# A change to a kernel

A Trainium2 kernel in raw Bass. Each change is traced through the code before it is run; then its result is given, and at the end why.

## The inputs

From the reference program:

~~~python
kernel_name = 'mk_conv_preact_d1_conv_nchw96_1ca507'
_drawn_inputs = setup_inputs
def setup_inputs(seed: int = 0):
    np.random.seed(seed)
    _w = jnp.asarray
    def _rec_inputs():
        import jax
        import jax.numpy as jnp
        _gk = jax.random.key(seed)
        x = -0.0001476 + 0.9999 * jax.random.normal(jax.random.fold_in(_gk, 1), (8, 96, 224, 224), jnp.float32)
        return x
    x = _rec_inputs()
    def _L0_conv_setup():
        import jax, jax.numpy as jnp
        import numpy as np
        WT_LEVELS = 3
        def haar2d(x):
            a = x[:, :, 0::2, 0::2]
            b = x[:, :, 0::2, 1::2]
            c = x[:, :, 1::2, 0::2]
            d = x[:, :, 1::2, 1::2]
            ll = (a + b + c + d) * 0.5
            lh = (a - b + c - d) * 0.5
            hl = (a + b - c - d) * 0.5
            hh = (a - b - c + d) * 0.5
            return jnp.stack([ll, lh, hl, hh], axis=2)
        def ihaar2d(co):
            ll, lh, hl, hh = (co[:, :, 0], co[:, :, 1], co[:, :, 2], co[:, :, 3])
            a = (ll + lh + hl + hh) * 0.5
            b = (ll - lh + hl - hh) * 0.5
            c = (ll + lh - hl - hh) * 0.5
            d = (ll - lh - hl + hh) * 0.5
            B, C, h, w = ll.shape
            top = jnp.stack([a, b], axis=-1).reshape(B, C, h, 2 * w)
            bot = jnp.stack([c, d], axis=-1).reshape(B, C, h, 2 * w)
            return jnp.stack([top, bot], axis=3).reshape(B, C, 2 * h, 2 * w)
        def dwconv(x, w):
            return jax.lax.conv_general_dilated(x, w, (1, 1), 'SAME', dimension_numbers=('NCHW', 'OIHW', 'NCHW'), feature_group_count=x.shape[1])
        key = jax.random.key(seed)
        ks = jax.random.split(key, 5)
        B, C, H, W, K, L = (8, 96, 224, 224, 5, WT_LEVELS)
        x = jax.random.normal(ks[0], (B, C, H, W), jnp.float32)
        base_w = jax.random.normal(ks[1], (C, 1, K, K), jnp.float32) * 0.1
        base_b = jax.random.normal(ks[2], (C,), jnp.float32) * 0.01
        base_scale = jnp.ones((1, C, 1, 1), jnp.float32)
        wconv_w = jax.random.normal(ks[3], (L, 4 * C, 1, K, K), jnp.float32) * 0.1
        wscale = jnp.full((L, 1, 4 * C, 1, 1), 0.1, jnp.float32)
        return {'x': x, 'base_w': base_w, 'base_b': base_b, 'base_scale': base_scale, 'wconv_w': wconv_w, 'wscale': wscale}
    _L0_conv_all = _L0_conv_setup()
    _L0_conv_in = {k: v for k, v in _L0_conv_all.items() if k in ('base_w', 'base_b', 'base_scale', 'wconv_w', 'wscale', )}
    del _L0_conv_all
    return {
        "x": x,
        "L0_conv_base_w": _L0_conv_in["base_w"],
        "L0_conv_base_b": _L0_conv_in["base_b"],
        "L0_conv_base_scale": _L0_conv_in["base_scale"],
        "L0_conv_wconv_w": _L0_conv_in["wconv_w"],
        "L0_conv_wscale": _L0_conv_in["wscale"],
    }
def setup_inputs(seed=0):
    import zlib
    import numpy as np
    out = dict(_drawn_inputs(seed))
    spreads = {'L0_conv_base_scale': (1.0, 0.2), 'L0_conv_wscale': (0.10000000149011612, 0.6)}
    factors = {'L0_conv_base_b': 6.488}
    for name, (base, spread) in spreads.items():
        noise = np.random.default_rng([zlib.crc32(name.encode()), seed]).standard_normal(out[name].shape)
        drawn = base * np.exp(spread * noise) if base else spread * noise
        out[name] = jnp.asarray(drawn.astype(out[name].dtype))
    for name, factor in factors.items():
        out[name] = (out[name] * factor).astype(out[name].dtype)
    return out
~~~

## The kernel

This version passes the check below.

~~~python
from contextlib import ExitStack
import concourse.bass as bass
from concourse import mybir
def build(nc, x, base_w, base_b, base_scale, wconv_w, wscale, ident_c, avg_c, mask_c, out):
    f32 = mybir.dt.float32
    f16 = mybir.dt.float16
    ALU = mybir.AluOpType
    ACT = mybir.ActivationFunctionType
    B, C, H, W = x.shape
    GC = 3
    G = C // GC
    RC, CC = 8, 16
    KS = 5
    REACH = 4
    WIN_R, WIN_C = RC + 2 * REACH, CC + 2 * REACH
    PATCH = 2 * KS
    PAD_R, PAD_C = RC - 2, CC - 2
    TAB_R, TAB_C = PATCH + 2 * PAD_R, PATCH + 2 * PAD_C
    LV = 3
    S_X, S_W = 4.0, 256.0
    HALVES = 2
    IMG = B // HALVES
    PITCH = 32
    CR = H // RC
    NB = W // CC
    HB = NB // 2
    HC = W // 2
    ROW = RC * W
    UNITS = 6
    SLOTS = 6
    AHEAD = 2
    TURNS = C // SLOTS
    EPS = 1e-5
    CELL = LV * 2 * SLOTS
    Q4 = 4 * HC
    MEAN_UNIT, VAR_UNIT = 2, 3
    MEAN_AT, VAR_AT = 508, 510
    ctx = ExitStack()
    with ctx:
        def sb(name, shape, dt=f32):
            return ctx.enter_context(nc.sbuf_tensor(name, shape, dt))
        def sem(name):
            return ctx.enter_context(nc.semaphore(name))
        X = sb("X", [128, SLOTS, HALVES, ROW])
        XN = sb("XN", [128, 2, HALVES, ROW])
        RS = sb("RS", [128, ROW // 2])
        D1 = sb("D1", [128, HALVES, Q4])
        D1p = sb("D1p", [128, 2 * Q4])
        B1 = sb("B1", [128, 2 * Q4])
        RS2 = sb("RS2", [128, Q4])
        D2 = sb("D2", [128, Q4 // 2])
        D2p = sb("D2p", [64, Q4])
        B2 = sb("B2", [128, 4, RC, CC])
        XH = sb("XH", [128, HALVES, NB, 130], f16)
        XL = sb("XL", [128, HALVES, NB, 130], f16)
        XH1 = sb("XH1", [128, HB, 130], f16)
        XL1 = sb("XL1", [128, HB, 130], f16)
        XH2 = sb("XH2", [128, 4, 66], f16)
        XL2 = sb("XL2", [128, 4, 66], f16)
        TL = sb("TL", [128, WIN_R, WIN_C, LV, 2, SLOTS], f16)
        TW = sb("TW", [128, 2, LV, 2, WIN_R, WIN_C], f16)
        N2q = sb("N2q", [64, Q4])
        N2m = sb("N2m", [128, Q4 // 2])
        N1r = sb("N1r", [128, 2 * Q4])
        N1m = sb("N1m", [128, HALVES, Q4])
        ident = sb("ident", [128, 128])
        avg = sb("avg", [128, 128])
        mask = sb("mask", [128, 1])
        bias = sb("bias", [128, C])
        ST = sb("ST", [128, HALVES, GC * 4, 6])
        MV = sb("MV", [128, HALVES, 2])
        GM = sb("GM", [128, HALVES])
        SQ = sb("SQ", [128, 4, HALVES])
        RG = sb("RG", [128, HALVES])
        spare = sb("spare", [128, 1])
        ZT = sb("ZT", [PATCH * PATCH, 4, TURNS, LV, 2, SLOTS], f16)
        O = [[ctx.enter_context(nc.psum_tensor(f"O{p}{b}", [128, 512], f32)) for b in range(2)] for p in range(2)]
        S = [[ctx.enter_context(nc.psum_tensor(f"S{p}{b}", [128, 512], f32)) for b in range(2)] for p in range(2)]
        xn_flat = XN[:, :, :, :].rearrange("p a h n -> p (a h n)")
        off = [0]
        def carve(n):
            off[0] += n
            return xn_flat[0:C, off[0] - n:off[0]]
        WCf, AAf, HHf = carve(LV * 4 * 25), carve(LV * 4 * 25), carve(LV * 4 * 25)
        BWf, WSf, BSf, ZZf = carve(25), carve(LV * 4), carve(1), carve(LV * 4 * PATCH * PATCH)
        zero_n = TURNS * 4 * TAB_R * TAB_C * CELL // 128 // 2
        zeros = xn_flat[:, off[0] + 1:off[0] + 1 + zero_n // 2].bitcast(f16)
        table = nc.dram_tensor("table", [TURNS, 4, TAB_R, TAB_C, CELL], f16, kind="Internal")
        consts_in = sem("consts_in")
        weights_in = sem("weights_in")
        cleared = sem("cleared")
        zeros_ready = sem("zeros_ready")
        pads_clear = sem("pads_clear")
        table_zero = sem("table_zero")
        table_first = sem("table_first")
        table_rest = sem("table_rest")
        chain = sem("chain")
        z_ready = sem("z_ready")
        z_turned = sem("z_turned")
        z_high = sem("z_high")
        z_low = sem("z_low")
        x_in = [sem(f"x_in{s}") for s in range(SLOTS)]
        stored = [sem(f"stored{s}") for s in range(SLOTS)]
        tl_in = sem("tl_in")
        tw_done = sem("tw_done")
        mv_ready = sem("mv_ready")
        vq_ready = sem("vq_ready")
        xn_done = sem("xn_done")
        d1_done = sem("d1_done")
        rs_done = sem("rs_done")
        d1p_in = sem("d1p_in")
        b1_done = sem("b1_done")
        d2_done = sem("d2_done")
        d2p_in = sem("d2p_in")
        b2_done = sem("b2_done")
        turned = sem("turned")
        high = sem("high")
        low = sem("low")
        mm_done = sem("mm_done")
        fin = sem("fin")
        n2q_done = sem("n2q_done")
        rs2_done = sem("rs2_done")
        stat_step = sem("stat_step")
        root_done = sem("root_done")
        var_first = sem("var_first")
        stat_mm = sem("stat_mm")
        n1r_evac = sem("n1r_evac")
        n2m_in = sem("n2m_in")
        n1r_done = sem("n1r_done")
        n1m_in = sem("n1m_in")
        xadd_done = sem("xadd_done")
        block = ctx.enter_context(nc.Block())
        def wait(eng, s, per_channel, i, k, const=0):
            v = i * (per_channel * SLOTS) + (per_channel * k + const)
            if not isinstance(v, int) or v > 0:
                eng.wait_ge(s, v)
        def count(per_channel, i, k, const=0):
            return i * (per_channel * SLOTS) + (per_channel * k + const)
        XDMA = 16 * B
        TLDMA = 16 * RC * 2
        def first_of(i, k):
            return isinstance(i, int) and i == 0 and k == 0
        def past_end(i, k):
            return isinstance(i, int) and i * SLOTS + k >= C
        @block.sync
        def _(sp):
            def held(value):
                return value if isinstance(value, int) else sp.compute_val(value)
            def held_address(elements, size):
                at = held(elements)
                held(at * size)
                return at
            def wait_held(s, value):
                if not isinstance(value, int) or value > 0:
                    sp.wait_ge(s, value)
            def plane(t, b, at):
                return bass.AP(t.tensor, at + b * C * H * W, [[ROW, CR], [1, ROW]])
            def load_x(i, k):
                s = k % SLOTS
                at = held_address((i * SLOTS + k) * (H * W), 4)
                before = held(count(0, 0, 0, (i + k // SLOTS) * XDMA))
                wait_held(stored[s], before)
                for b in range(B):
                    h, bb = b // IMG, b % IMG
                    sp.dma_start(X[PITCH * bb:PITCH * bb + CR, s, h, :], plane(x, b, at)).then_inc(x_in[s], 16)
            def store_x(i, k):
                s = k % SLOTS
                at = held_address((i * SLOTS + k) * (H * W), 4)
                full = held(count(1, i, k, 1))
                wait_held(xadd_done, full)
                for b in range(B):
                    h, bb = b // IMG, b % IMG
                    sp.dma_start(plane(out, b, at), X[PITCH * bb:PITCH * bb + CR, s, h, :]).then_inc(stored[s], 16)
            def load_matrices(i, t, rows=range(RC)):
                corner = PAD_R * TAB_C * CELL
                at = held_address((i + t) * (4 * TAB_R * TAB_C * CELL) + corner, 2)
                packed = held(count(1, i + t, 0))
                wait_held(tw_done, packed)
                for r in rows:
                    for pc in range(2):
                        fixed = ((2 * (r % 2) + pc) * TAB_R - 2 * (r // 2)) * TAB_C * CELL
                        src = bass.AP(table, at + fixed, [[2 * CELL, CC // 2], [TAB_C * CELL, WIN_R],
                                                          [1, WIN_C * CELL]])
                        dst = TL[CC * r + pc:CC * r + CC:2, :, :, :, :, :]
                        sp.dma_start(dst.rearrange("p r c l a s -> p r (c l a s)"), src).then_inc(tl_in, 16)
            def d1_move(i, k):
                v, w = held(count(1, i, k, 1)), held(count(1, i, k))
                wait_held(d1_done, v)
                wait_held(b1_done, w)
                wait_held(d2_done, w)
                for h in range(HALVES):
                    sp.dma_start(D1p[64 * h:64 * h + 64, :], D1[:, h, :]).then_inc(d1p_in, 16)
            def d2_move(i, k):
                v, w = held(count(1, i, k, 1)), held(count(1, i, k))
                wait_held(d2_done, v)
                wait_held(b2_done, w)
                sp.dma_start(D2p[:, :], D2[:, :]).then_inc(d2p_in, 16)
            def n2_move(i, k):
                v, w = held(count(1, i, k, 1)), held(count(1, i, k))
                wait_held(n2q_done, v)
                wait_held(n1r_done, w)
                sp.dma_start(N2m[:, :], N2q[:, :]).then_inc(n2m_in, 16)
            def n1_move(i, k):
                v, w = held(count(1, i, k, 1)), held(count(1, i, k))
                wait_held(n1r_done, v)
                wait_held(xadd_done, w)
                for h in range(HALVES):
                    sp.dma_start(N1m[:, h, :], N1r[64 * h:64 * h + 64, :]).then_inc(n1m_in, 16)
            sp.dma_start(WCf.rearrange("c (l n) -> c l n", l=LV),
                         wconv_w.rearrange("l (c s) a b -> c l (s a b)", s=4)).then_inc(weights_in, 16)
            sp.dma_start(BWf, base_w.rearrange("c a b -> c (a b)")).then_inc(weights_in, 16)
            sp.dma_start(WSf.rearrange("c (l n) -> c l n", l=LV),
                         wscale.rearrange("l (c s) -> c l s", s=4)).then_inc(weights_in, 16)
            sp.dma_start(BSf, base_scale.rearrange("(c o) -> c o", o=1)).then_inc(weights_in, 16)
            sp.dma_start(ident[:, :], ident_c).then_inc(consts_in, 16)
            sp.dma_start(avg[:, :], avg_c).then_inc(consts_in, 16)
            sp.dma_start(mask[:, :], mask_c).then_inc(consts_in, 16)
            sp.dma_start(bias[:, :], base_b.partition_broadcast(128)).then_inc(consts_in, 16)
            sp.wait_ge(cleared, 3)
            for k in range(GC):
                load_x(0, k)
            flat = table.ap().rearrange("g q r c n -> (g q r c n)").rearrange("(a p n) -> a p n", a=2, p=128)
            sp.wait_ge(zeros_ready, 1)
            for a in range(2):
                sp.dma_start(flat[a], zeros).then_inc(table_zero, 16)
            load_x(0, GC)
            sp.wait_ge(table_zero, 32)
            sp.wait_ge(z_low, LV)
            def write_table(turns, s):
                for t in turns:
                    for q in range(4):
                        stored_q = 2 * (q // 2) + 1 - q % 2
                        dst = table.ap()[t, stored_q, PAD_R:PAD_R + PATCH, PAD_C:PAD_C + PATCH, :]
                        sp.dma_start(dst, ZT[:, q, t, :, :, :].rearrange("p l a s -> p (l a s)")).then_inc(s, 16)
            write_table([0], table_first)
            sp.wait_ge(table_first, 16 * 4)
            load_matrices(0, 0)
            d1_move(0, 0)
            d2_move(0, 0)
            def turn(i):
                for k in range(SLOTS):
                    if not first_of(i, k):
                        n1_move(i, k - 1)
                    if not past_end(i, k + 4):
                        load_x(i, k + 4)
                    if not past_end(i, k + 1):
                        d1_move(i, k + 1)
                    matrices = k == SLOTS - 2 and not past_end(i + 1, 0)
                    if matrices:
                        sp.wait_ge(table_rest, 16 * 4 * (TURNS - 1))
                        load_matrices(i, 1, range(0, RC // 2))
                    n2_move(i, k)
                    if not past_end(i, k + 1):
                        d2_move(i, k + 1)
                    if matrices:
                        load_matrices(i, 1, range(RC // 2, RC))
                    if not first_of(i, k):
                        store_x(i, k - 1)
                    if isinstance(i, int) and i == 0 and 0 < k < 4:
                        write_table(range(1 + 5 * (k - 1), 1 + 5 * k), table_rest)
            turn(0)
            with sp.Fori(1, TURNS - 1) as i:
                turn(i)
            turn(TURNS - 1)
            n1_move(TURNS, -1)
            store_x(TURNS, -1)
            for s in range(SLOTS):
                sp.wait_ge(stored[s], TURNS * XDMA)
        @block.gpsimd
        def _(pool):
            nc.gpsimd.memset(X[:, 4:6, :, :], 0.0).then_inc(cleared, 1)
            def d1_sum(i, k):
                wait(pool, xn_done, 1, i, k, 1)
                wait(pool, d1p_in, 32, i, k)
                for h in range(HALVES):
                    if h == 0:
                        wait(pool, d1_done, 1, i, k)
                    else:
                        wait(pool, rs_done, 3, i, k, 2)
                    v = XN[:, k % 2, h, :].rearrange("p (jr two c) -> p jr two c", two=2, c=CC)
                    nc.gpsimd.tensor_tensor(RS[:, :].rearrange("p (jr c) -> p jr c", c=CC), v[:, :, 0, :],
                                            v[:, :, 1, :], ALU.add).then_inc(rs_done, 1)
                    wait(pool, rs_done, 3, i, k, 2 * h + 1)
                    t = RS[:, :].rearrange("p (j r q two) -> p r j q two", j=NB, r=4, two=2)
                    o = D1[:, h, :].rearrange("p (r j q) -> p r j q", r=4, q=CC // 2)[:, :, :, ::-1]
                    nc.gpsimd.tensor_tensor(o, t[:, :, :, :, 0], t[:, :, :, :, 1],
                                            ALU.add).then_inc(d1_done if h else rs_done, 1)
            def d2_sum(i, k):
                wait(pool, d1p_in, 32, i, k, 32)
                wait(pool, d2p_in, 16, i, k)
                v = D1p[:, :].rearrange("p (r two c) -> p r two c", two=2, c=HC)
                nc.gpsimd.tensor_tensor(RS2[:, :].rearrange("p (r c) -> p r c", r=4), v[:, :, 0, :], v[:, :, 1, :],
                                        ALU.add).then_inc(rs2_done, 1)
                wait(pool, rs2_done, 1, i, k, 1)
                t = RS2[:, :].rearrange("p (n two) -> p n two", two=2)
                nc.gpsimd.tensor_tensor(D2[:, :], t[:, :, 0], t[:, :, 1], ALU.add).then_inc(d2_done, 1)
            def up(v, cols):
                return v.rearrange("p (r c o) -> p r c o", r=4, o=1).to_broadcast([128, 4, cols, 2])
            def n1_add(i, k):
                wait(pool, n2m_in, 16, i, k, 16)
                wait(pool, n1r_evac, 1, i, k, 1)
                v = N1r[:, :].rearrange("p (r two c d) -> p r two c d", two=2, c=HC // 2, d=2)
                for a in range(2):
                    op = nc.gpsimd.tensor_tensor(v[:, :, a, :, :], v[:, :, a, :, :], up(N2m[:, :], HC // 2), ALU.add)
                op.then_inc(n1r_done, 1)
            def x_add(i, k):
                wait(pool, n1m_in, 32, i, k, 32)
                wait(pool, fin, 4, i, k, 4)
                for h in range(HALVES):
                    v = X[:, k % SLOTS, h, :].rearrange("p (r two c d) -> p r two c d", two=2, c=HC, d=2)
                    for a in range(2):
                        op = nc.gpsimd.tensor_tensor(v[:, :, a, :, :], v[:, :, a, :, :], up(N1m[:, h, :], HC), ALU.add)
                op.then_inc(xadd_done, 1)
            d1_sum(0, 0)
            d2_sum(0, 0)
            def turn(i):
                for k in range(SLOTS):
                    if not first_of(i, k):
                        n1_add(i, k - 1)
                    if not past_end(i, k + 1):
                        d1_sum(i, k + 1)
                    if not first_of(i, k):
                        x_add(i, k - 1)
                    if not past_end(i, k + 1):
                        d2_sum(i, k + 1)
            turn(0)
            with pool.Fori(1, TURNS - 1) as i:
                turn(i)
            turn(TURNS - 1)
            n1_add(TURNS, -1)
            x_add(TURNS, -1)
        def split_dst(u, hi):
            if u < 4:
                h, c = u // 2, u % 2
                return (XH if hi else XL)[:, h, HB * c:HB * c + HB, 1:129]
            if u == 4:
                return (XH2 if hi else XL2)[:, :, 1:65]
            return (XH1 if hi else XL1)[:, :, 1:129]
        def banks(u):
            return [(0, 2), (2, 4)] if u == 4 else [(0, 4), (4, 7)]
        def rows_of(u):
            return 64 if u == 4 else 128
        def split_wait(eng, u, i, k):
            last = (2, 2, 4, 4, 5, 6)[u] - UNITS
            wait(eng, mm_done, UNITS, i, k, last)
        @block.scalar
        def _(act):
            nc.scalar.memzero(X[:, 2:4, :, :]).then_inc(cleared, 1)
            for lv in range(LV):
                act.wait_ge(z_turned, lv + 1)
                src = S[lv // 2][lv % 2][0:PATCH * PATCH, 0:4 * C].rearrange("p (t s) -> p t s", s=SLOTS)
                dst = ZT[:, :, :, lv, 0, :].rearrange("p q t s -> p (q t) s")
                nc.scalar.activation(dst, src, ACT.Copy).then_inc(z_high, 1)
            def high_part(i, k, u):
                split_wait(act, u, i, k)
                for b, (j0, j1) in enumerate(banks(u)):
                    wait(act, turned, 2 * UNITS, i, k, 2 * u + b + 1)
                    src = S[u % 2][b][:, 0:(j1 - j0) * 128].rearrange("p (j m) -> p j m", m=128)[:, :, 0:rows_of(u)]
                    nc.scalar.activation(split_dst(u, True)[:, j0:j1, :], src, ACT.Copy).then_inc(high, 1)
            def pack(i, k, lv):
                if lv == 0:
                    act.wait_ge(tl_in, (i + k // SLOTS + 1) * TLDMA)
                    wait(act, mm_done, UNITS, i, k - 1)
                src = TL[:, :, :, lv, :, k % SLOTS].rearrange("p r c a -> p a (r c)")
                dst = TW[:, k % 2, lv, :, :, :].rearrange("p a r c -> p a (r c)")
                op = nc.scalar.activation(dst, src, ACT.Copy)
                if lv == LV - 1:
                    op.then_inc(tw_done, 1)
            def b1_copy(i, k):
                wait(act, d1p_in, 32, i, k, 32)
                wait(act, turned, 2 * UNITS, i, k - 1, 2 * UNITS)
                src = D1p[:, :].rearrange("p (r j c) -> p r j c", r=RC, c=CC)
                dst = B1[:, :].rearrange("p (j r c) -> p r j c", r=RC, c=CC)[:, :, :, ::-1]
                nc.scalar.activation(dst, src, ACT.Copy).then_inc(b1_done, 1)
            def b2_copy(i, k):
                wait(act, d2p_in, 16, i, k, 16)
                wait(act, turned, 2 * UNITS, i, k - 1, 2 * UNITS - 2)
                v = D2p[:, :].rearrange("p (r c) -> p r c", r=RC)
                src = v[:, :, 0:48].rearrange("p r (j c) -> p r j c", c=CC)
                dst = B2[0:64, 0:3, :, :].rearrange("p j r c -> p r j c")[:, :, :, ::-1]
                nc.scalar.activation(dst, src, ACT.Copy)
                nc.scalar.activation(B2[0:64, 3, :, 8:16][:, :, ::-1], v[:, :, 48:56], ACT.Copy).then_inc(b2_done, 1)
            def n2_evac(i, k):
                wait(act, mm_done, UNITS, i, k, 5)
                wait(act, n2m_in, 16, i, k)
                for b in range(2):
                    op = nc.scalar.activation(N2q[:, b * 224:b * 224 + 224], O[0][b][0:64, 0:224], ACT.Copy,
                                              scale=0.25 / (4 * S_X * S_W))
                op.then_inc(n2q_done, 1)
            def n1_evac(i, k):
                wait(act, mm_done, UNITS, i, k, 6)
                wait(act, n1m_in, 32, i, k)
                for b in range(2):
                    op = nc.scalar.activation(N1r[:, b * Q4:b * Q4 + Q4], O[1][b][:, 0:Q4], ACT.Identity,
                                              scale=0.5 / (2 * S_X * S_W), bias=bias[:, bass.ds(i * SLOTS + k, 1)])
                op.then_inc(n1r_evac, 1)
            def root():
                nc.scalar.activation(SQ[:, 1, :], SQ[:, 0, :], ACT.Sqrt).then_inc(root_done, 1)
            act.wait_ge(var_first, 1)
            root()
            act.wait_ge(pads_clear, 7)
            act.wait_ge(consts_in, 64)
            for u in range(AHEAD):
                high_part(0, 0, u)
            for lv in range(LV):
                pack(0, 0, lv)
            def turn(i):
                for k in range(SLOTS):
                    for u in range(UNITS):
                        v = u + AHEAD
                        if not past_end(i, k + v // UNITS):
                            high_part(i, k + v // UNITS, v % UNITS)
                        if v == VAR_UNIT and k % GC == GC - 1 and not past_end(i, k + 1):
                            wait(act, low, 2 * UNITS, i, k, 2 * v + 2)
                            root()
                        if k < SLOTS - 1 and u < LV:
                            pack(i, k + 1, u)
                        if k == SLOTS - 1 and u >= UNITS - LV and not past_end(i, k + 1):
                            pack(i, k + 1, u - (UNITS - LV))
                        if u == 0:
                            b2_copy(i, k)
                        if u == 1:
                            b1_copy(i, k)
                        if u == 4:
                            n2_evac(i, k)
                    n1_evac(i, k)
            turn(0)
            with act.Fori(1, TURNS - 1) as i:
                turn(i)
            turn(TURNS - 1)
        @block.vector
        def _(dve):
            links = [0]
            def link(op):
                links[0] += 1
                op.then_inc(chain, 1)
                dve.wait_ge(chain, links[0])
            nc.vector.memset(X[:, 0:2, :, :], 0.0).then_inc(cleared, 1)
            nc.vector.memset(zeros, 0.0).then_inc(zeros_ready, 1)
            for t in (XH, XL):
                nc.vector.memset(t[:, :, :, :], 0.0).then_inc(pads_clear, 1)
            for t in (XH1, XL1, XH2, XL2):
                nc.vector.memset(t[:, :, :], 0.0).then_inc(pads_clear, 1)
            nc.vector.memset(B2[:, :, :, :], 0.0).then_inc(pads_clear, 1)
            dve.wait_ge(weights_in, 64)
            WC = WCf.rearrange("c (ls n) -> c ls n", n=25)
            link(nc.vector.tensor_tensor(WC, WC, WSf.rearrange("c (ls o) -> c ls o", o=1)
                                         .to_broadcast([C, LV * 4, 25]), ALU.mult))
            W4 = WCf.rearrange("c (lp two n) -> c lp two n", two=2, n=25)
            A4 = AAf.rearrange("c (lp two n) -> c lp two n", two=2, n=25)
            link(nc.vector.tensor_tensor(A4[:, :, 0, :], W4[:, :, 0, :], W4[:, :, 1, :], ALU.add))
            link(nc.vector.tensor_tensor(A4[:, :, 1, :], W4[:, :, 0, :], W4[:, :, 1, :], ALU.subtract))
            A2 = AAf.rearrange("c (l two n) -> c l two n", l=LV, two=2)
            H2 = HHf.rearrange("c (l two n) -> c l two n", l=LV, two=2)
            link(nc.vector.tensor_tensor(H2[:, :, 0, :], A2[:, :, 0, :], A2[:, :, 1, :], ALU.add))
            link(nc.vector.tensor_tensor(H2[:, :, 1, :], A2[:, :, 0, :], A2[:, :, 1, :], ALU.subtract))
            HV = HHf.rearrange("c (l x a b) -> c l x a b", l=LV, x=4, a=KS)
            Z = ZZf.rearrange("c (l q a b) -> c l q a b", l=LV, q=4, a=PATCH)
            for q in range(4):
                for o in range(4):
                    link(nc.vector.tensor_scalar(Z[:, :, q, o // 2::2, o % 2::2], HV[:, :, q ^ o, :, :],
                                                 0.25 * S_W, None, ALU.mult))
            BW = BWf.rearrange("c (a b) -> c a b", a=KS)
            link(nc.vector.tensor_scalar(BWf, BWf, BSf, S_W, ALU.mult, ALU.mult))
            for q in range(4):
                t = Z[:, 0, q, q // 2 + 2:q // 2 + 2 + KS, q % 2 + 2:q % 2 + 2 + KS]
                op = nc.vector.tensor_tensor(t, t, BW, ALU.add)
                if q == 3:
                    op.then_inc(z_ready, 1)
                else:
                    link(op)
            for lv in range(LV):
                dve.wait_ge(z_high, lv + 1)
                src = S[lv // 2][lv % 2][0:PATCH * PATCH, 0:4 * C].rearrange("p (t s) -> p t s", s=SLOTS)
                z = ZT[:, :, :, lv, :, :].rearrange("p q t a s -> p (q t) a s")
                nc.vector.tensor_tensor(z[:, :, 1, :], src, z[:, :, 0, :], ALU.subtract).then_inc(z_low, 1)
            def chan_stats(i, k, h):
                dve.wait_ge(x_in[k % SLOTS], (i + k // SLOTS + 1) * XDMA)
                for c in range(4):
                    op = nc.vector.bn_stats(ST[:, h, 4 * (k % GC) + c, :], X[:, k % SLOTS, h, c * Q4:(c + 1) * Q4])
                return op
            STEPS = 8
            def step(op, i, gk, n):
                op.then_inc(stat_step, 1)
                dve.wait_ge(stat_step, i * (2 * STEPS) + (gk * STEPS + n))
            def stats_mean(last, i, gk):
                step(last, i, gk, 1)
                nc.vector.memset(spare[:, :], 0.0)
                for h in range(HALVES):
                    op = nc.vector.bn_aggr(MV[:, h, :], ST[:, h, :, :].rearrange("p a b -> p (a b)"))
                op.then_inc(mv_ready, 1)
            def take_mean(bank):
                return nc.vector.tensor_copy(GM[:, :], bank[:, MEAN_AT:MEAN_AT + HALVES])
            def stats_var(i, gk):
                step(nc.vector.tensor_tensor(SQ[:, 0, :], MV[:, :, 0], GM[:, :], ALU.subtract), i, gk, 2)
                step(nc.vector.tensor_tensor(SQ[:, 1, :], SQ[:, 0, :], SQ[:, 0, :], ALU.mult), i, gk, 3)
                nc.vector.tensor_tensor(SQ[:, 2, :], SQ[:, 1, :], MV[:, :, 1], ALU.add).then_inc(vq_ready, 1)
            def take_var(bank):
                return nc.vector.tensor_scalar(SQ[:, 0, :], bank[:, VAR_AT:VAR_AT + HALVES], EPS, None, ALU.add)
            def stats_scale(i, gk):
                dve.wait_ge(root_done, i * 2 + (gk + 1))
                step(nc.vector.reciprocal(SQ[:, 1, :], SQ[:, 1, :]), i, gk, 4)
                step(nc.vector.tensor_tensor(SQ[:, 3, :], SQ[:, 1, :], SQ[:, 1, :], ALU.mult), i, gk, 5)
                step(nc.vector.tensor_tensor(SQ[:, 3, :], SQ[:, 3, :], SQ[:, 0, :], ALU.mult), i, gk, 6)
                step(nc.vector.tensor_scalar(SQ[:, 3, :], SQ[:, 3, :], -0.5, 1.5, ALU.mult, ALU.add), i, gk, 7)
                step(nc.vector.scalar_tensor_tensor(RG[:, :], SQ[:, 1, :], mask[:, 0:1], SQ[:, 3, :], ALU.mult,
                                                    ALU.mult), i, gk, 8)
            def normalise(i, k):
                wait(dve, turned, 2 * UNITS, i, k - 2, 8)
                wait(dve, d1_done, 1, i, k - 1)
                for h in range(HALVES):
                    src = X[:, k % SLOTS, h, :].rearrange("p (r j c) -> p r j c", r=RC, c=CC)
                    dst = XN[:, k % 2, h, :].rearrange("p (j r c) -> p r j c", r=RC, c=CC)[:, :, :, ::-1]
                    op = nc.vector.tensor_scalar(dst, src, GM[:, h:h + 1], RG[:, h:h + 1], ALU.subtract, ALU.mult)
                op.then_inc(xn_done, 1)
            def low_part(i, k, u):
                for b, (j0, j1) in enumerate(banks(u)):
                    wait(dve, high, 2 * UNITS, i, k, 2 * u + b + 1)
                    src = S[u % 2][b][:, 0:(j1 - j0) * 128].rearrange("p (j m) -> p j m", m=128)[:, :, 0:rows_of(u)]
                    op = nc.vector.tensor_tensor(split_dst(u, False)[:, j0:j1, :], src,
                                                 split_dst(u, True)[:, j0:j1, :], ALU.subtract)
                    if b == 0:
                        op.then_inc(low, 1)
                return op
            def final(i, k, u):
                wait(dve, mm_done, UNITS, i, k, u + 1)
                h, c = u // 2, u % 2
                for b in range(2):
                    t = X[:, k % SLOTS, h, :].rearrange("p (b r w) -> p b r w", b=2, r=4)[:, b, :, HC * c:HC * c + HC]
                    op = nc.vector.scalar_tensor_tensor(t, O[u % 2][b][:, 0:Q4].rearrange("p (r w) -> p r w", r=4),
                                                        1.0 / (S_X * S_W), t, ALU.mult, ALU.add)
                op.then_inc(fin, 1)
            dve.wait_ge(consts_in, 64)
            for k in range(GC):
                for h in range(HALVES):
                    last = chan_stats(0, k, h)
            stats_mean(last, 0, 0)
            dve.wait_ge(stat_mm, 1)
            link(take_mean(S[1][1]))
            stats_var(0, 0)
            dve.wait_ge(stat_mm, 2)
            take_var(S[1][1]).then_inc(var_first, 1)
            stats_scale(0, 0)
            dve.wait_ge(table_zero, 32)
            normalise(0, 0)
            dve.wait_ge(pads_clear, 7)
            for u in range(AHEAD):
                low_part(0, 0, u).then_inc(low, 1)
            def turn(i):
                for k in range(SLOTS):
                    kk, gk = k % GC, k // GC + 1
                    more = not past_end(i, k - kk + GC)
                    if kk == GC - 1 and more:
                        stats_mean(last_stats, i, gk)
                    if kk < GC - 1:
                        normalise(i, k + 1)
                    for u in range(UNITS):
                        v = u + AHEAD
                        if not past_end(i, k + v // UNITS):
                            last = low_part(i, k + v // UNITS, v % UNITS)
                            if more and kk == GC - 1 and v in (MEAN_UNIT, VAR_UNIT):
                                take = take_mean if v == MEAN_UNIT else take_var
                                take(S[v % 2][1]).then_inc(low, 1)
                                wait(dve, low, 2 * UNITS, i, k, 2 * v + 2)
                                if v == MEAN_UNIT:
                                    stats_var(i, gk)
                                else:
                                    stats_scale(i, gk)
                                    normalise(i, k + 1)
                            else:
                                last.then_inc(low, 1)
                        if more and kk < GC - 1 and u in (1, 3):
                            chan_stats(i, k + GC, u // 2)
                        if more and kk == GC - 2 and u >= UNITS - 2:
                            last_stats = chan_stats(i, k + GC + 1, u - (UNITS - 2))
                        if u < 4:
                            final(i, k, u)
            turn(0)
            with dve.Fori(1, TURNS - 1) as i:
                turn(i)
            turn(TURNS - 1)
        @block.tensor
        def _(pe):
            def average(i, gk, var, bank):
                pe.wait_ge(vq_ready if var else mv_ready, i * 2 + (gk + 1))
                rhs, at = (SQ[:, 2, :], VAR_AT) if var else (MV[:, :, 0], MEAN_AT)
                return nc.tensor.matmul(bank[:, at:at + HALVES], avg[:, :], rhs, start=True, stop=True)
            def transposes(i, k, u, stat=None):
                if u < 4:
                    wait(pe, xn_done, 1, i, k, 1)
                elif u == 4:
                    wait(pe, b2_done, 1, i, k, 1)
                else:
                    wait(pe, b1_done, 1, i, k, 1)
                for b, (j0, j1) in enumerate(banks(u)):
                    wait(pe, low, 2 * UNITS, i, k, 2 * (u - 2) + b + 1)
                    bank = S[u % 2][b]
                    for j in range(j0, j1):
                        if u < 4:
                            src = XN[:, k % 2, u // 2, 128 * (HB * (u % 2) + j):128 * (HB * (u % 2) + j) + 128]
                        elif u == 4:
                            src = B2[:, j, :, :].rearrange("p r c -> p (r c)")
                        else:
                            src = B1[:, 128 * j:128 * j + 128]
                        op = nc.tensor.transpose(bank[:, (j - j0) * 128:(j - j0) * 128 + 128], src, ident[:, :])
                    if b == 1 and stat is not None:
                        op = average(i, stat[0], stat[1], bank)
                    op.then_inc(turned, 1)
            def products(i, k, u):
                if u < 4:
                    lv, width, c0 = 0, HC, HC * (u % 2)
                    hi, lo = XH[:, u // 2, :, :], XL[:, u // 2, :, :]
                    nblk = NB
                    wait(pe, low, 2 * UNITS, i, k, 2 * (u // 2 * 2 + 2))
                elif u == 4:
                    lv, width, c0, nblk, hi, lo = 2, W // 4, 0, 4, XH2, XL2
                    wait(pe, low, 2 * UNITS, i, k, 2 * u + 2)
                else:
                    lv, width, c0, nblk, hi, lo = 1, HC, 0, HB, XH1, XL1
                    wait(pe, low, 2 * UNITS, i, k, 2 * u + 2)
                m = rows_of(u)
                if u == 0:
                    wait(pe, n2q_done, 1, i, k)
                elif u == 1:
                    wait(pe, n1r_evac, 1, i, k)
                else:
                    wait(pe, fin, 4, i, k, u - 1)
                if u == 0:
                    wait(pe, tw_done, 1, i, k, 1)
                begun = [False, False]
                def product(j, part, wp, dy, b, r0, rows):
                    a0 = max(CC * j - REACH, c0)
                    a1 = min(CC * j - REACH + WIN_C, c0 + width)
                    if a1 <= a0:
                        return None
                    w0 = a0 - (CC * j - REACH)
                    lhs = (lo if part else hi)[rows, j, 1 + dy:1 + dy + m]
                    rhs = TW[rows, k % 2, lv, wp, r0:r0 + 4, w0:w0 + a1 - a0]
                    dst = O[u % 2][b][0:m, 0:4 * width].rearrange("p (r w) -> p r w", r=4)[:, :, a0 - c0:a1 - c0]
                    op = nc.tensor.matmul(dst, lhs, rhs, start=not begun[b], stop=True, skip_group_check=True)
                    begun[b] = True
                    return op
                every = slice(0, 128)
                top, bottom = (slice(0, 64), slice(64, 128)) if m == 128 else (every, every)
                op = None
                for j in range(nblk):
                    for part in range(2):
                        for b, r0 in ((0, 4), (1, 8)):
                            for wp in range(2 - part):
                                op = product(j, part, wp, 0, b, r0, every) or op
                for j in range(nblk):
                    for part in range(2):
                        for wp in range(2 - part):
                            op = product(j, part, wp, -1, 0, 12, bottom) or op
                            op = product(j, part, wp, 1, 1, 0, top) or op
                op.then_inc(mm_done, 1)
            pe.wait_ge(consts_in, 64)
            pe.wait_ge(z_ready, 1)
            for lv in range(LV):
                for q in range(4):
                    n = PATCH * PATCH
                    op = nc.tensor.transpose(S[lv // 2][lv % 2][0:n, C * q:C * q + C],
                                             ZZf[:, (4 * lv + q) * n:(4 * lv + q + 1) * n], ident[0:C, 0:C])
                op.then_inc(z_turned, 1)
            average(0, 0, False, S[1][1]).then_inc(stat_mm, 1)
            average(0, 0, True, S[1][1]).then_inc(stat_mm, 1)
            pe.wait_ge(pads_clear, 7)
            pe.wait_ge(z_low, LV)
            for u in range(AHEAD):
                transposes(0, 0, u)
            def turn(i):
                for k in range(SLOTS):
                    kk, gk = k % GC, k // GC + 1
                    more = not past_end(i, k - kk + GC)
                    for u in range(UNITS):
                        v = u + AHEAD
                        if not past_end(i, k + v // UNITS):
                            stat = (gk, v == VAR_UNIT) if more and kk == GC - 1 and v in (MEAN_UNIT, VAR_UNIT) else None
                            transposes(i, k + v // UNITS, v % UNITS, stat)
                        products(i, k, u)
            turn(0)
            with pe.Fori(1, TURNS - 1) as i:
                turn(i)
            turn(TURNS - 1)
def kernel(x, L0_conv_base_w, L0_conv_base_b, L0_conv_base_scale, L0_conv_wconv_w, L0_conv_wscale):
    import numpy as np
    import concourse.bacc as bacc
    from concourse.bass_utils import run_bass_kernel_spmd
    f32 = np.float32
    B, C, H, W = x.shape
    L = L0_conv_wconv_w.shape[0]
    PITCH, CR = 32, H // 8
    row = np.arange(128)
    pixel = row % PITCH < CR
    avg = ((row[:, None] // PITCH == row[None, :] // PITCH) & pixel[:, None] & pixel[None, :]).astype(f32) / f32(CR)
    arrays = {
        "x": np.ascontiguousarray(x),
        "base_w": np.ascontiguousarray(L0_conv_base_w[:, 0, ::-1, ::-1]),
        "base_b": np.ascontiguousarray(L0_conv_base_b),
        "base_scale": np.ascontiguousarray(L0_conv_base_scale).reshape(C),
        "wconv_w": np.ascontiguousarray(L0_conv_wconv_w[:, :, 0, ::-1, ::-1]),
        "wscale": np.ascontiguousarray(L0_conv_wscale).reshape(L, 4 * C),
        "ident": np.eye(128, dtype=f32),
        "avg": avg,
        "mask": (pixel.astype(f32) * f32(4.0)).reshape(128, 1),
    }
    nc = bacc.Bacc("TRN2", target_bir_lowering=False, num_devices=1)
    f = mybir.dt.float32
    args = [nc.dram_tensor(f"in_{n}", a.shape, f, kind="ExternalInput").ap() for n, a in arrays.items()]
    out = nc.dram_tensor("out", (B, C, H, W), f, kind="ExternalOutput").ap()
    build(nc, *args, out)
    return run_bass_kernel_spmd(nc, [{f"in_{n}": a for n, a in arrays.items()}], core_ids=[0]).results[0]["out"]
~~~

## The check

Each version is built for the chip and then run in the instruction-level simulator with its race detector on. The run must end, and the outputs must be finite and agree with the reference within bounds. A version can fail by a data race, a semaphore race, a deadlock, NaN or inf, wrong values, a read of memory that it has not written, or a refusal by the build. The simulator fills memory that was never written with NaN and refuses most reads of bytes that still belong to an earlier tile.

## Change 1, to the kernel above

~~~diff
--- before.py
+++ after.py
@@ -383,15 +383,15 @@
             def n2_evac(i, k):
                 wait(act, mm_done, UNITS, i, k, 5)
                 wait(act, n2m_in, 16, i, k)
-                for b in range(2):
-                    op = nc.scalar.activation(N2q[:, b * 224:b * 224 + 224], O[0][b][0:64, 0:224], ACT.Copy,
-                                              scale=0.25 / (4 * S_X * S_W))
-                op.then_inc(n2q_done, 1)
+                nc.scalar.activation(N2q[:, :], O[0][0][0:64, 0:Q4], ACT.Copy,
+                                     scale=0.25 / (4 * S_X * S_W)).then_inc(n2q_done, 1)
             def n1_evac(i, k):
                 wait(act, mm_done, UNITS, i, k, 6)
                 wait(act, n1m_in, 32, i, k)
                 for b in range(2):
-                    op = nc.scalar.activation(N1r[:, b * Q4:b * Q4 + Q4], O[1][b][:, 0:Q4], ACT.Identity,
+                    dst = N1r[:, :].rearrange("p (r b w) -> p b r w", r=RC, b=2)[:, b, :, :]
+                    src = O[1][b][:, 0:Q4].rearrange("p (r w) -> p r w", r=RC)
+                    op = nc.scalar.activation(dst, src, ACT.Identity,
                                               scale=0.5 / (2 * S_X * S_W), bias=bias[:, bass.ds(i * SLOTS + k, 1)])
                 op.then_inc(n1r_evac, 1)
             def root():
@@ -526,8 +526,9 @@
                 wait(dve, mm_done, UNITS, i, k, u + 1)
                 h, c = u // 2, u % 2
                 for b in range(2):
-                    t = X[:, k % SLOTS, h, :].rearrange("p (b r w) -> p b r w", b=2, r=4)[:, b, :, HC * c:HC * c + HC]
-                    op = nc.vector.scalar_tensor_tensor(t, O[u % 2][b][:, 0:Q4].rearrange("p (r w) -> p r w", r=4),
+                    at = HC * c + HC // 2 * b
+                    t = X[:, k % SLOTS, h, :].rearrange("p (r w) -> p r w", r=RC)[:, :, at:at + HC // 2]
+                    op = nc.vector.scalar_tensor_tensor(t, O[u % 2][b][:, 0:Q4].rearrange("p (r w) -> p r w", r=RC),
                                                         1.0 / (S_X * S_W), t, ALU.mult, ALU.add)
                 op.then_inc(fin, 1)
             dve.wait_ge(consts_in, 64)
@@ -627,32 +628,48 @@
                     wait(pe, fin, 4, i, k, u - 1)
                 if u == 0:
                     wait(pe, tw_done, 1, i, k, 1)
+                wide = HC // 2
                 begun = [False, False]
-                def product(j, part, wp, dy, b, r0, rows):
-                    a0 = max(CC * j - REACH, c0)
-                    a1 = min(CC * j - REACH + WIN_C, c0 + width)
-                    if a1 <= a0:
-                        return None
+                def product(b, j, part, wp, dy, rows):
+                    b0 = c0 + wide * b
+                    a0 = max(CC * j - REACH, b0)
+                    a1 = min(CC * j - REACH + WIN_C, b0 + wide)
                     w0 = a0 - (CC * j - REACH)
+                    o0, o1 = {0: (0, RC), -1: (0, REACH), 1: (RC - REACH, RC)}[dy]
+                    r0 = o0 + REACH - RC * dy
                     lhs = (lo if part else hi)[rows, j, 1 + dy:1 + dy + m]
-                    rhs = TW[rows, k % 2, lv, wp, r0:r0 + 4, w0:w0 + a1 - a0]
-                    dst = O[u % 2][b][0:m, 0:4 * width].rearrange("p (r w) -> p r w", r=4)[:, :, a0 - c0:a1 - c0]
-                    op = nc.tensor.matmul(dst, lhs, rhs, start=not begun[b], stop=True, skip_group_check=True)
+                    rhs = TW[rows, k % 2, lv, wp, r0:r0 + o1 - o0, w0:w0 + a1 - a0]
+                    dst = O[u % 2][b][0:m, 0:RC * wide].rearrange("p (r w) -> p r w", r=RC)
+                    op = nc.tensor.matmul(dst[:, o0:o1, a0 - b0:a1 - b0], lhs, rhs, start=not begun[b], stop=True,
+                                          skip_group_check=True)
                     begun[b] = True
                     return op
+                def blocks(b):
+                    b0 = c0 + wide * b
+                    return [j for j in range(nblk) if CC * j - REACH < b0 + wide and CC * j - REACH + WIN_C > b0]
+                nbank = width // wide
                 every = slice(0, 128)
                 top, bottom = (slice(0, 64), slice(64, 128)) if m == 128 else (every, every)
-                op = None
-                for j in range(nblk):
-                    for part in range(2):
-                        for b, r0 in ((0, 4), (1, 8)):
+                def own_cells(js):
+                    for j in js:
+                        for part in range(2):
+                            for b in range(nbank):
+                                if j in blocks(b):
+                                    for wp in range(2 - part):
+                                        product(b, j, part, wp, 0, every)
+                def other_cells(b):
+                    above, below = blocks(b), blocks(nbank - 1 - b)
+                    for n in range(max(len(above), len(below))):
+                        for part in range(2):
                             for wp in range(2 - part):
-                                op = product(j, part, wp, 0, b, r0, every) or op
-                for j in range(nblk):
-                    for part in range(2):
-                        for wp in range(2 - part):
-                            op = product(j, part, wp, -1, 0, 12, bottom) or op
-                            op = product(j, part, wp, 1, 1, 0, top) or op
+                                if n < len(above):
+                                    op = product(b, above[n], part, wp, -1, bottom)
+                                if n < len(below):
+                                    op = product(nbank - 1 - b, below[n], part, wp, 1, top)
+                    return op
+                for b in range(nbank):
+                    own_cells(range(nblk * b // nbank, nblk * (b + 1) // nbank))
+                    op = other_cells(b)
                 op.then_inc(mm_done, 1)
             pe.wait_ge(consts_in, 64)
             pe.wait_ge(z_ready, 1)
~~~

### Trace

1. The diff, in order.
 - `n2_evac`: one ScalarE read of O[0][0][0:64, 0:448] into N2q replaces two 224-wide reads from two banks. `n2q_done` still gets one increment.
 - `n1_evac`: the destination in N1r is now viewed as (r b w), and the source bank as 8 rows.
 - `final`: bank b now covers 8 rows by 56 columns of X instead of 4 rows by 112.
 - `products`: each bank holds 8 rows by 56 columns. `product`, `blocks`, `own_cells` and `other_cells` set the new order. O banks, TW slices, XH/XL slices and `mm_done` are touched.

2. Bank geometry. `wide = HC // 2` = 56, and `RC * wide` = 448 fp32 = 1792 bytes, inside a 2 KiB bank. For u 0..3 and 5, width 112 gives `nbank` = 2. For u = 4, width is W//4 = 56, so `nbank` = 1 and only O[0][0] is written. The largest matmul is 8 x 24 = 192 columns, under 512.

3. Does `n2_evac` read exactly what u = 4 writes, in N2q's order? The bank is "p (r w)" with r = 8 and w = 56, so element r*56 + w. The old layout placed bank b (rows 4b..4b+3, each 56 wide) at 224b, which is the same linear order. N2q is [64, 448], and the output partitions are m = 64. O[0][1] is no longer read for this unit. It closes.

4. N1r: "(r b w)" with r = 8, b = 2 gives w = 56, hence position r*112 + 56b + w. Before, bank b at 448b held rows 4b..4b+3 of 112, again r*112 + column. `n1_add` views N1r as (r two c d) with rows of 112, and this matches. All 896 elements are written by the two copies, with the increment on the second.

5. `final`: `at = HC * c + HC // 2 * b` gives 0, 56, 112, 168 for (c,b). X rows are 224 wide, and t is [128, 8, 56], matching the source. The last range is 168..224. The DVE instruction has one PSUM tensor input, so the two-PSUM-input problem named in the Trainium skill's PSUM page does not arise.

6. Which blocks does each bank get, and can a slice be empty now that `if a1 <= a0: return None` is gone? `blocks(b)` keeps j with 16j-4 < b0+56 and 16j+20 > b0.
 - u = 0: bank 0 gets 0..3, bank 1 gets 3..7.
 - u = 1: b0 = 112 gets 6..10, b0 = 168 gets 10..13.
 - u = 5 (nblk 7): 0..3 and 3..6. u = 4 (nblk 4): 0..3.
 Both inequalities guarantee a0 < a1. Example u = 0, j = 3, b = 1: a0 = 56, a1 = 68, w0 = 12, reading TW columns 12..24, in bounds.

7. Window rows. For dy = 0, o = 0..8 and r0 = 4, reading rows 4..12; the old pair of (0,4) and (1,8) read 4..8 and 8..12. For dy = -1, o = 0..4 and r0 = 0+4+8 = 12, as before. For dy = 1, o = 4..8 and r0 = 4+4-8 = 0, as before. The `lhs` shift 1+dy and the bottom/top choice also match the old code.

8. Is each product emitted exactly once? `own_cells` covers range(0,7) then range(7,14) for nblk 14; for nblk 7, 0..2 then 3..6; for nblk 4, 0..3. `other_cells(b)` does dy = -1 for bank b and dy = +1 for bank nbank-1-b. With two banks, b = 0 and 1 together give each bank both signs once. With one bank both go to bank 0 once. Nothing is doubled or missing. In u = 0, the own cells of j = 0..6 come first, then the (0,-1) and (1,+1) cells, then j = 7 for bank 1, then (1,-1) and (0,+1).

9. Does a start come late and wipe a partial sum? `begun[b]` permits one start per bank. In u = 1 the first half has only j = 6 for bank 0, so bank 1 is opened by the top product of `other_cells(0)`, j = 10, covering rows 4..8 only. The PSUM page says such a matmul clears the written bits of the whole bank over the quadrants written, after which a matmul without it overwrites where the bit is clear and adds where set. Output partitions are all 128 even though K is 64, so all quadrants clear. Later dy = 0 products overwrite rows 0..4 and add on rows 4..8 where touched. Unit 5 opens bank 1 likewise with j = 3. Correct sums follow.

10. Is every element of each bank written before it is read? The dy = 0 products of bank 0 in u = 0 cover columns 0..56 with j = 0..3; bank 1 covers 56..112 with 3..7. In u = 1, 6..10 and 10..13 reach 168 and 224. All 8 rows are included. Yes.

11. Can two row tiles meet in one bank? Bottom (rows 64..127) goes to bank b and top (0..63) to the other bank, so adjacent pairs differ in bank. Bank 0 gets bottom in `other_cells(0)` and top in `other_cells(1)`. Between them `own_cells` issues full-row products: in u = 0 three for j = 7, in u = 1 j = 7..13, in u = 5 j = 3..6. These use every row group, so top and bottom work for one bank are separated; the TensorE page says matmuls start and complete in program order. In u = 4 m = 64, so both use every row.

12. Handshakes. `mm_done` sits on the op returned by the last `other_cells`, the last one issued (in u = 0 a lone bottom product, n = 4). Completion in program order makes it cover the earlier top ones.
 O reuse: u = 2 waits for fin 1, u = 3 for fin 2, u = 4 for fin 3, u = 5 for fin 4; u = 0 waits for `n2q_done`, u = 1 for `n1r_evac`. O[0][1], which u = 4 skips, was last read by `final` of u = 2, and u = 4's fin wait of 3 precedes the next channel's u = 0 on the same queue. No bank is overwritten early. The `low` wait of u < 4 covers both halves of the h image, so any j 0..13 is ready.

13. Forecast. No fault was found. The riskiest new access is the half-row product that opens bank 1 in units 1, 3 and 5; `start=not begun[b]` with all 128 output partitions closes it, and the intervening full-row products close the row-tile question. The residual doubt is how strictly the detector treats row tiles. The version should pass.

Verdict before the run: it passes the check (chance of passing: 90 in 100).

### Result

The version failed with a data race.

~~~text
PsumBankConflict: PSUM bank conflict (core 0): PE WRITE(O01) and the earlier PE WRITE(O01) both use PSUM bank 1, partitions 0-31, and nothing orders them: the earlier instruction is PE instruction #86 and engine PE is only synchronized with PE instructions through #28. PSUM collision: two Tensor Engine matmuls from different row tiles (stationary operands at SBUF partitions 0 and 64, tiling mode 64x128) write the same PSUM bank quadrant (partitions 0-127 and 0-127) without ordering. The PE array runs different row tiles of one tiling mode concurrently; on trn2 this is NRT error 1004 (PSUM_COLLISION) at 4 or more fp32 columns per matmul and silently wrong sums at 1-2 columns.
Prior Instruction I-4432 :  PE Matmult out=[dt.float32@O01_set+276:[[512, 128], [56, 4], [1, 4]]] in=[dt.float16@TW_set:[[4608, 64], [24, 4], [1, 4]], dt.float16@XL_set+912:[[3640, 64], [1, 128]]] start_tensor_calc=False stop_tensor_calc=True tile_size=(64, 128) tile_position=(0, 0) 
Current Instruction I-4436 :  PE Matmult out=[dt.float32@O01_set:[[512, 128], [56, 4], [1, 12]]] in=[dt.float16@TW_set+295212:[[4608, 64], [24, 4], [1, 12]], dt.float16@XH_set+233350:[[3640, 64], [1, 128]]] start_tensor_calc=False stop_tensor_calc=True tile_size=(64, 128) tile_position=(64, 0) 
~~~

## Trying a fix

The prior write, I-4432, is at row tile (0, 0): XL+912 is j = 7, dy = 1, and O01+276 is rows 4..8, columns 52..56. It is the last top product of `other_cells(0)` in u = 0. The current write, I-4436, is at row tile (64, 0): XH, j = 3, dy = -1, O01 rows 0..4, the first bottom product of `other_cells(1)`. Only three full-row j = 7 products stand between, and no wait. Step 11 took them for a separator; queue order does not order different row tiles of one tiling mode in one bank × quadrant. `op = other_cells(b)`, run for both banks, swaps their row tiles; before, top kept to bank 1 and bottom to bank 0. Bank 0 and units 1, 2, 3 and 5 slip alike. A completion wait before the swap orders both banks and keeps the paired tiles.

~~~diff
--- before.py
+++ after.py
@@ -118,4 +118,5 @@
         low = sem("low")
         mm_done = sem("mm_done")
+        half_done = sem("half_done")
         fin = sem("fin")
         n2q_done = sem("n2q_done")
@@ -670,5 +671,9 @@
                 for b in range(nbank):
                     own_cells(range(nblk * b // nbank, nblk * (b + 1) // nbank))
+                    if b:
+                        wait(pe, half_done, UNITS - 1, i, k, min(u, 4) + 1)
                     op = other_cells(b)
+                    if b < nbank - 1:
+                        op.then_inc(half_done, 1)
                 op.then_inc(mm_done, 1)
             pe.wait_ge(consts_in, 64)
~~~

The last product of `other_cells(0)` now signals, and `other_cells(1)` waits for it, so both banks change row tile only after completion. Units 0..3 and 5 give five increments per channel, waited for as 1..5; u = 4 has one bank and gives none. The next increment follows the wait in PE order, so the count cannot race or deadlock. The risks are one more register-valued wait count in the loop and a value fault hidden so far; both look small. Chance of passing: 89 in 100.

The patched version passed the check.

The run confirms that one completion wait before `other_cells(1)` clears the conflict, and that counts and values pass; the patched version was not run on a chip. It cures the fault, since both banks swap row tiles only after `other_cells(0)` has completed. Given up is any overlap between the products of `other_cells(0)` and those of `other_cells(1)`. The column split and the paired row tiles stay.

## Why change 1 failed

The rule is in the error message and on the Trainium skill's PSUM page: different row tiles of one tiling mode must not write one bank × quadrant at the same time, and software must order them. In the first kernel, each two-bank unit sent its `bottom` products to bank 0 and its `top` products to bank 1, so no bank met both row tiles within a unit. Whether a chip would collide across the full-row products in between was not run.

The trace in hindsight. Step 11 went wrong. It found that each bank receives both tiles, then closed with "These use every row group, so top and bottom work for one bank are separated". That took full-row matmuls between the two as an ordering. Start and completion in program order is not mutual exclusion: the TensorE page that the step leans on also shows row tiles issued about 4 ns apart and overlapping.

The printed code would have shown the gap. In the failing version `products` has no wait between `other_cells(0)` and `other_cells(1)`, and `mm_done` is incremented only after both. The patched version adds that wait.

Step 13 named detector strictness as residual doubt, yet declared the row-tile question closed. The handshakes of step 12 hold, but they order one unit against another, not the two rounds inside a unit.

To carry over. When a change lets one PSUM bank × quadrant receive matmuls from different row tiles of one tiling mode, look for a completion-semaphore wait or an explicit drain between the two row tiles. Do not take program order, or full-row matmuls in between, as that wait.
